# A change to a kernel

A Trainium2 kernel in raw Bass. Each change is traced through the code before it is run; then its result is given, and at the end why.

## The inputs

The reference program's inputs, by name, type and shape:

~~~text
x: float32 [2, 512, 512]
ctx_768: float32 [2, 8192, 384]
L0_xattn_Wq: float32 [512, 512]
L0_xattn_bq: float32 [512]
L0_xattn_Wk: float32 [384, 512]
L0_xattn_bk: float32 [512]
L0_xattn_Wv: float32 [384, 512]
L0_xattn_bv: float32 [512]
L0_xattn_W1: float32 [512, 1024]
L0_xattn_b1: float32 [1024]
L0_xattn_W2: float32 [1024, 512]
L0_xattn_b2: float32 [512]
L0_attn_ln1_g: float32 [512]
L0_attn_ln1_b: float32 [512]
L0_attn_ln2_g: float32 [512]
L0_attn_ln2_b: float32 [512]
L0_attn_rms_w: float32 [512]
L0_attn_in_proj_w: float32 [512, 1024]
L0_attn_conv_w: float32 [512, 4]
L0_attn_conv_b: float32 [512]
L0_attn_x_proj_w: float32 [512, 96]
L0_attn_dt_proj_w: float32 [64, 512]
L0_attn_dt_proj_b: float32 [512]
L0_attn_A_log: float32 [512, 16]
L0_attn_D_param: float32 [512]
L0_attn_out_proj_w: float32 [512, 512]
L0_attn_ffn_w1: float32 [512, 2048]
L0_attn_ffn_b1: float32 [2048]
L0_attn_ffn_w2: float32 [2048, 512]
L0_attn_ffn_b2: float32 [512]
L0_ffn_W_fc: float32 [2048, 512]
L0_ffn_b_fc: float32 [2048]
L0_ffn_A_fc: float32 [16, 512]
L0_ffn_B_fc: float32 [2048, 16]
L0_ffn_W_proj: float32 [512, 2048]
L0_ffn_b_proj: float32 [512]
L0_ffn_A_proj: float32 [16, 2048]
L0_ffn_B_proj: float32 [512, 16]
~~~

## The kernel

This version passes the check below. Parts that the changes do not touch are left out, as marked.

~~~python
from contextlib import ExitStack
import numpy as np
import concourse.bass as bass
from concourse import mybir
P = 128
F32 = mybir.dt.float32
F32R = mybir.dt.float32r
ALU = mybir.AluOpType
ACT = mybir.ActivationFunctionType
AX = mybir.AxisListType
NB = 2
NTOK = 512
NT = NTOK // P
D = 512
KD = D // P
SEQ = 8192
CD = 384
KC = CD // P
NH = 16
HD = D // NH
HG = P // HD
NG = NH // HG
CH = 1024
NCH = SEQ // CH
MT = CH // P
BLK = CH // 512
SCALE = 1.0 / float(np.sqrt(HD))
HE = HD + 1
VE = 2 * HE
F1 = 2 * D
F2 = 4 * D
NS = 16
RK = 64
TAPS = 4
LR = 16
LORA_SCALE = 2.0
QMAX = 127.0
MAGIC = float(3 << 22)
LOWEST = -3.0e38
EPS = 1e-5
PAIRS = NH * MT // 2
SPG = PAIRS // NG
A_UNITS = NT * BLK
A_AHEAD = SPG + 5
LO_POOL = 640
WORK_BANKS = 2
SB_BANK = 2
O_BANK = 6
SIDE_BANK = 7
SIDE_AT = {0: ("K", 0), KC: ("K", 1), 2 * KC: ("V", 0), 3 * KC: ("V", 1)}
SIDE_AHEAD = 2
M_STEP = 13
P_SLOTS = 3
T_LAG = 8
LEAD_SIDE = [(kind, g, i) for kind, g in (("K", 0), ("V", 0), ("V", 1), ("K", 1)) for i in range(2)]
def slot_of(u):
    return 1 if u == PAIRS - 1 else u % P_SLOTS
def slot_age(u):
    return next(d for d in range(1, PAIRS) if slot_of((u - d) % PAIRS) == slot_of(u))
PV_CREDIT = 4
def step_units(last):
    steps = []
    for u in range(PAIRS):
        g, j = divmod(u, SPG)
        before, after, side, rows = [], [], None, None
        of = g + SIDE_AHEAD
        if j < 4 * KC and (not last or of < NG):
            kind, i = SIDE_AT[j // KC * KC]
            side = ((kind, of, i), j % KC)
        if j == M_STEP and (not last or g + 1 < NG):
            rows = ("M", g + 1, 0)
        if u % 4 == 0 and u >= T_LAG:
            before.append(("T", (u - T_LAG) // 4, 0))
        n = 2 * (u + A_AHEAD)
        for where, m in ((before, n), (after, n + 1)):
            if not last or m < NH * A_UNITS:
                where.append(("A", m // A_UNITS, m % A_UNITS))
        steps.append((before, after, side, rows))
    tail = [("T", NH - 2, 0), ("T", NH - 1, 0)]
    return steps, tail
def positions(steps, tail):
    work = [x for before, after, _, _ in steps for x in before + after] + tail
    side = []
    for _, _, part, rows in steps:
        if rows:
            side.append(rows)
        if part and part[1] == KC - 1:
            side.append(part[0])
    return {x: i for i, x in enumerate(work)}, {x: i for i, x in enumerate(side)}
LEAD_A = [("A", n // A_UNITS, n % A_UNITS) for n in range(2 * A_AHEAD)]
LEAD_IN = LEAD_SIDE + LEAD_A[:HG * A_UNITS + 4] + [("M", 0, 0)] + LEAD_A[HG * A_UNITS + 4:]
BODY, LAST = step_units(False), step_units(True)
LEAD_POS = {x: i for i, x in enumerate(LEAD_A)}, {x: i for i, x in enumerate(LEAD_SIDE + [("M", 0, 0)])}
BODY_POS, LAST_POS = positions(*BODY), positions(*LAST)
LEAD_N, BODY_N, LAST_N = ([len(q) for q in p] for p in (LEAD_POS, BODY_POS, LAST_POS))
ALL_N = [LEAD_N[q] + (NCH - 1) * BODY_N[q] + LAST_N[q] for q in range(2)]
assert LEAD_N[0] % WORK_BANKS == 0 and BODY_N[0] % WORK_BANKS == 0 and ALL_N[0] % WORK_BANKS == 0
STAGES = [("ln_q_T", NT), ("q", KD), ("att_T", NT), ("xw1", F1 // P), ("xw2", NT), ("rms_T", NT),
          ("xz", 2 * KD), ("dbc", 1), ("dt", KD), ("ssm", KD), ("mix_out", NT), ("ln2_T", NT),
          ("ffn1", F2 // P), ("ffn2", NT), ("ln3_T", NT), ("lora1", 1), ("fc", F2 // P), ("lora2", 1),
          ("proj", NT)]
UNIT = {}
DENSE_PER = 0
for _name, _n in STAGES:
    UNIT[_name] = DENSE_PER
    DENSE_PER += _n
DENSE_USES = [len(range(i, DENSE_PER, 8)) for i in range(8)]
SIGNALS = [w for w in range(DENSE_PER) if not UNIT["ssm"] <= w < UNIT["ssm"] + KD]
READY_USES = [sum(w % 8 == i for w in SIGNALS) for i in range(8)]
READY_AT = {w: sum(v % 8 == w % 8 and v <= w for v in SIGNALS) for w in SIGNALS}
NORM_PER = 5 * NT
VCH_PER = 86
N_SQRT = 6
N_BARRIERS = 6
def emit(nc, t_in, out, stop=None):
    with ExitStack() as ctx:
        def sem(name):
            return ctx.enter_context(nc.semaphore(name))
        def sb(name, shape, dt=F32, c=ctx):
            return c.enter_context(nc.sbuf_tensor(name, shape, dt))
        wfc_q = nc.dram_tensor("wfc_q", (P, KD * F2), F32, kind="Internal").ap()
        wproj_q = nc.dram_tensor("wproj_q", (P, KD * F2), F32, kind="Internal").ap()
        bc_rows = nc.dram_tensor("bc_rows", (2 * NS * NTOK,), F32, kind="Internal").ap()
# ... lines 124 to 136 left out
        s_bar = sem("s_bar")
        s_x = sem("s_x")
        s_wq = sem("s_wq")
        s_var = sem("s_var")
        s_std = sem("s_std")
        s_ready = [sem(f"s_ready{i}") for i in range(8)]
        s_free = [sem(f"s_free{i}") for i in range(8)]
        s_norm = sem("s_norm")
        s_qsplit = sem("s_qsplit")
        s_qs = [sem(f"s_qs{g}") for g in range(NG)]
        s_ctx = sem("s_ctx")
        s_work = sem("s_work")
        s_wfree = sem("s_wfree")
        s_side = sem("s_side")
        s_sfree = sem("s_sfree")
        s_kvh = sem("s_kvh")
        s_ks = [sem(f"s_ks{g}") for g in range(NG)]
        s_fin = sem("s_fin")
        s_dm = sem("s_dm")
        s_nm = sem("s_nm")
        s_mrow = [sem(f"s_mrow{g}") for g in range(NG)]
        s_alpha = sem("s_alpha")
        s_resc = sem("s_resc")
# ... lines 160 to 185 left out
        ps = ctx.enter_context(nc.psum_tensor("ps", [P, 8, 512], F32))
# ... lines 187 to 196 left out
        COL = {}
        at = 0
# ... lines 199 to 202 left out
        def col(n, i=0):
            return cols[:, COL[n][0] + i:COL[n][0] + i + 1]
        def bank(w):
            return ps[:, w % 8, :]
# ... lines 207 to 211 left out
        qs = sb("qs", [P, NH, NTOK], F32R, att)
        Oacc = sb("Oacc", [P, NH * NT, HE], c=att)
# ... lines 214 to 219 left out
        QH = sb("QH", [P, KD, NTOK], F32R, qscope)
        QL = sb("QL", [P, KD, NTOK], F32R, qscope)
        qscope.close()
        ks = sb("ks", [P, NH, CH], F32R, att)
        KH = sb("KH", [P, CH], F32R, att)
        KL = sb("KL", [P, CH], F32R, att)
        cT = sb("cT", [P, KC, CH], c=att)
        V = sb("V", [P, NG, MT * HG, VE], F32R, att)
# ... lines 228 to 268 left out
        BC = sb("BC", [P, 2, NS, NTOK], c=mscope)
# ... lines 270 to 286 left out
        block = ctx.enter_context(nc.Block())
        def carry(eng):
            eng.sem_inc(s_carry)
        def barrier(eng, b, n):
            carry(eng)
            eng.drain().then_inc(s_bar, 1)
            eng.wait_ge(s_bar, b * (5 * N_BARRIERS) + 5 * (n + 1))
            carry(eng)
        def unit_ready(eng, b, w):
            eng.wait_ge(s_ready[w % 8], b * READY_USES[w % 8] + READY_AT[w])
        def unit_free(eng, b, w):
            eng.wait_ge(s_free[w % 8], b * DENSE_USES[w % 8] + (w // 8 + 1))
        def unit_emptied(eng, b, w):
            eng.wait_ge(s_free[w % 8], b * DENSE_USES[w % 8] + (w // 8 + 2))
        class Place:
            def __init__(self, b, c, last):
                self.b, self.last = b, last
                self.k = b * NCH + c
                self.steps, self.tail = LAST if last else BODY
                self.pos = LAST_POS if last else BODY_POS
                self.base = [b * ALL_N[q] + (c * BODY_N[q] + LEAD_N[q]) for q in range(2)]
                self.groups = b * (NCH * NG) + c * NG
                self.heads = b * (NCH * NH) + c * NH
            def work(self, x):
                return self.base[0] + (self.pos[0][x] + 1)
            def side(self, x):
                return self.base[1] + (self.pos[1][x] + 1)
            def work_bank(self, x):
                return ps[:, self.pos[0][x] % WORK_BANKS, :]
        def keys_stacked(eng, at, g):
            eng.wait_ge(s_ks[g % NG], (at.k + (g // NG + 1)) * (48 * HG))
        class LeadIn(Place):
            def __init__(self, b):
                super().__init__(b, 0, False)
                self.pos, self.base = LEAD_POS, [b * n for n in ALL_N]
        def chunks(eng, b, run):
            with eng.Fori(0, NCH - 1) as c:
                run(Place(b, c, False))
            run(Place(b, NCH - 1, True))
        @block.sync
        def _(sp):
            for name, dst in (("Wk", Wk[:]), ("Wv", Wv[:])):
                sp.dma_start(dst, t_in[name].rearrange("(k p) n -> p k n", p=P)).then_inc(s_small, 16)
            sp.dma_start(cols[:, 0:COL["eps"][0]], t_in["cols"]).then_inc(s_small, 16)
            sp.dma_start(negA[:], t_in["A_log"].rearrange("(k p) n -> p k n", p=P)).then_inc(s_small, 16)
            for i, name in enumerate(("W_fcT", "W_projT")):
                sp.dma_start(qw[i][:].rearrange("p (k n) -> p k n", k=t_in[name].shape[0] // P),
                             t_in[name].rearrange("(k p) n -> p k n", p=P)).then_inc(s_qw[i], 16)
            for i, dst in enumerate((wfc_q, wproj_q)):
                sp.wait_ge(s_quant, i + 1)
                sp.dma_start(dst, qw[i][:]).then_inc(s_qstored[i], 16)
            for i in range(2):
                sp.wait_ge(s_qstored[i], 16)
            with sp.Fori(0, NB) as b:
                barrier(sp, b, 0)
                sp.dma_start(xin[:], t_in["x"][bass.ds(b, 1)].rearrange("b (t p) d -> p (b t) d", p=P)
                             ).then_inc(s_x, 16)
                sp.dma_start(Wq[:], t_in["Wq"].rearrange("(k p) n -> p k n", p=P)).then_inc(s_wq, 16)
                for g in range(NG):
                    unit_emptied(sp, b, UNIT["q"] + g)
                    for j in range(HG):
                        hi = QH[j * HD:(j + 1) * HD, g, :].bitcast(F32)
                        lo = QL[j * HD:(j + 1) * HD, g, :].bitcast(F32)
                        for r, src in enumerate((hi, hi, lo)):
                            sp.dma_start(qs[r * HD:(r + 1) * HD, g * HG + j, :].bitcast(F32), src).then_inc(s_qs[g], 16)
                for g in range(NG):
                    sp.wait_ge(s_qs[g], b * 16 * 3 * HG + 16 * 3 * HG)
                barrier(sp, b, 1)
                def stack_keys(at, g, x):
                    sp.wait_ge(s_sfree, at.side(x) + 1)
                    for j in range(HG):
                        hi = KH[j * HD:(j + 1) * HD, :].bitcast(F32)
                        lo = KL[j * HD:(j + 1) * HD, :].bitcast(F32)
                        for r, src in enumerate((hi, lo, hi)):
                            sp.dma_start(ks[r * HD:(r + 1) * HD, g * HG + j, :].bitcast(F32), src
                                         ).then_inc(s_ks[g], 16)
                def max_rows(at, g, x):
                    sp.wait_ge(s_sfree, at.side(x) + 1)
                    for r, src in enumerate((Th, Tl)):
                        sp.dma_start(qs[3 * HD + r:3 * HD + r + 1, g * HG:(g + 1) * HG, :]
                                     .rearrange("o j n -> o (j n)").bitcast(F32), src[:].bitcast(F32)
                                     ).then_inc(s_mrow[g], 16)
                def load_context(c):
                    sp.dma_start(cT[:], t_in["ctxT"][bass.ds(b, 1), :, bass.ds(c * CH, CH)]
                                 .rearrange("b (k p) m -> p (b k) m", p=P)).then_inc(s_ctx, 16)
# ... lines 372 to 375 left out
                def chunk(at, c):
                    for g in range(NG):
                        if not at.last or g + 2 < NG:
                            stack_keys(at, (g + 2) % NG, ("K", g + 2, 1))
                        if g == 1 and not at.last:
                            sp.wait_ge(s_side, at.side(("V", 3, 1)))
                            load_context(c + 1)
                        if not at.last or g + 1 < NG:
                            max_rows(at, (g + 1) % NG, ("M", g + 1, 0))
                with sp.Fori(0, NCH - 1) as c:
                    chunk(Place(b, c, False), c)
                chunk(Place(b, NCH - 1, True), NCH - 1)
                barrier(sp, b, 2)
                sp.dma_start(x_res[:], t_in["x"][bass.ds(b, 1)].rearrange("b (t p) d -> p (b t) d", p=P)
# ... lines 390 to 409 left out
                sp.dma_start(wB[:].rearrange("p (k n) -> p k n", k=F2 // P),
                             t_in["ffn_w2"].rearrange("(k p) n -> p k n", p=P)).then_inc(s_w["f2"], 16)
                for name, dst in (("A_fcT", lAf), ("A_projT", lAp)):
                    sp.dma_start(dst[:], t_in[name].rearrange("(k p) n -> p k n", p=P)).then_inc(s_w["fc"], 16)
                for name, dst in (("B_fcT", lBf), ("B_projT", lBp)):
                    sp.dma_start(dst[:], t_in[name]).then_inc(s_w["fc"], 16)
                unit_ready(sp, b, UNIT["ffn1"] + F2 // P - 1)
                sp.dma_start(wA[:], wfc_q).then_inc(s_w["fc"], 16)
# ... lines 418 to 425 left out
        def _(pool):
            pool.memset(ident[:], 0.0).then_inc(s_ident, 1)
            pool.wait_ge(s_ident, 1)
            pool.affine_select(out=ident[:], in_=ident[:], compare_op=ALU.not_equal, fill=1.0, base=0,
                               pattern=[[-1, P]], channel_multiplier=1).then_inc(s_ident, 1)
            for i in range(2):
                pool.wait_ge(s_absmax, i + 1)
                pool.partition_all_reduce(qstat[:, i, 1:2], qstat[:, i, 0:1], P,
                                          bass.bass_isa.ReduceOp.max).then_inc(s_allmax, 1)
            with pool.Fori(0, NB) as b:
                barrier(pool, b, 0)
                barrier(pool, b, 1)
                def rescale(at, of, g):
                    pool.wait_ge(s_alpha, at.groups + (of + 1))
                    r = slice(g * HG * NT, (g + 1) * HG * NT)
                    pool.tensor_tensor(Oacc[:, r, :], Oacc[:, r, :],
                                       al[:].unsqueeze(2).broadcast_to([P, HG * NT, HE]),
                                       ALU.mult).then_inc(s_resc, 1)
                    pool.wait_ge(s_resc, at.groups + (of + 1))
                def low_halves(at, u):
                    pool.wait_ge(s_hi, at.k * PAIRS + (u + 1))
                    i = slot_of(u)
                    pool.tensor_tensor(pl[:, i, 0:LO_POOL], pf[:, i, 0:LO_POOL],
                                       ph[:, i, 0:LO_POOL].bitcast(F32), ALU.subtract
                                       ).then_inc(s_lo_pool, 1)
                def add_out(at, x):
                    pool.wait_ge(s_wfree, at.work(x) + WORK_BANKS)
                    h = x[1]
                    r = slice(h * NT, (h + 1) * NT)
                    pool.tensor_tensor(Oacc[:, r, :], Oacc[:, r, :],
                                       osum[:, h % 2, :].rearrange("p (t e) -> p t e", t=NT),
                                       ALU.add).then_inc(s_oacc, 1)
                def chunk(at):
                    for u in range(PAIRS):
                        if u > 0:
                            low_halves(at, u - 1)
                        before, _, _, rows = at.steps[u]
                        for x in before:
                            if x[0] == "T":
                                add_out(at, x)
                        if rows:
                            rescale(at, rows[1], rows[1] % NG)
                    low_halves(at, PAIRS - 1)
                    for x in at.tail:
                        add_out(at, x)
                rescale(LeadIn(b), 0, 0)
                carry(pool)
                chunks(pool, b, chunk)
                barrier(pool, b, 2)
                barrier(pool, b, 3)
                for i in range(16):
                    e, q = divmod(i, 4)
                    if i == 0:
                        pool.wait_ge(s_bc, b * 16 + 16)
                    if q == 0:
                        pool.wait_ge(s_delta, b * KD + (e + 1))
                    if i >= 2:
                        pool.wait_ge(s_ysum, b * 16 + (i - 1))
                    pool.tensor_tensor(bx[:, i % 2, :, :], BC[:, 0, 4 * q:4 * q + 4, :],
                                       dx[:, e, :].unsqueeze(1).broadcast_to([P, 4, NTOK]),
                                       ALU.mult).then_inc(s_bx, 1)
                barrier(pool, b, 4)
                barrier(pool, b, 5)
        @block.vector
        def _(dve):
# ... lines 491 to 496 left out
            dve.wait_ge(s_wfree, WORK_BANKS)
            dve.memset(stats[:, 0, 0:1], 0.0).then_inc(s_sfree, 1)
            dve.wait_ge(s_sfree, 1)
            pre = 0
            for i in range(2):
                dve.wait_ge(s_qw[i], 16)
                dve.tensor_reduce(qstat[:, i, 0:1], qw[i][:], AX.X, ALU.max,
                                  apply_absolute_value=True).then_inc(s_absmax, 1)
            for i in range(2):
                dve.wait_ge(s_allmax, i + 1)
# ... lines 507 to 521 left out
            with dve.Fori(0, NB) as b:
                n = [0]
                def link(ins):
                    n[0] += 1
                    ins.then_inc(s_vch, 1)
                    dve.wait_ge(s_vch, b * VCH_PER + n[0])
                def empties(ins, w):
                    ins.then_inc(s_free[w % 8], 1)
                    unit_emptied(dve, b, w)
                roots = [0]
                def layernorm(src, dst, gain=None, shift=None, rms=False, signal=None):
                    for t in range(NT):
                        last = dve.bn_stats(stats[:, t, :], src[:, t, :])
                    link(last)
                    carry(dve)
                    for t in range(NT):
                        last = dve.bn_aggr(mv[:, t, :], stats[:, t, :])
                    link(last)
                    if rms:
                        link(dve.tensor_tensor(msq[:], mv[:, :, 0], mv[:, :, 0], ALU.mult))
                        link(dve.tensor_tensor(mv[:, :, 1], mv[:, :, 1], msq[:], ALU.add))
                    dve.tensor_scalar(msq[:], mv[:, :, 1], 0.0, None, ALU.add).then_inc(s_var, 1)
                    roots[0] += 1
                    dve.wait_ge(s_std, b * N_SQRT + roots[0])
                    link(dve.reciprocal(std[:], std[:]))
                    for t in range(NT):
                        r = std[:, t:t + 1]
                        if rms:
                            last = dve.scalar_tensor_tensor(dst[:, t, :], src[:, t, :], r, gain, ALU.mult,
                                                            ALU.mult)
                        else:
                            last = dve.tensor_scalar(dst[:, t, :], src[:, t, :], mv[:, t, 0:1], r,
                                                     ALU.subtract, ALU.mult)
                            if gain is not None:
                                link(last)
                                link(dve.tensor_tensor(dst[:, t, :], dst[:, t, :], gain, ALU.mult))
                                last = dve.tensor_tensor(dst[:, t, :], dst[:, t, :], shift, ALU.add)
                        if signal is not None:
                            last.then_inc(signal, 1)
                        else:
                            link(last)
                def turned(stage, dst):
                    for t in range(NT):
                        unit_ready(dve, b, UNIT[stage] + t)
                        w = UNIT[stage] + t
                        empties(dve.tensor_copy(dst[:, :, t * P:(t + 1) * P],
                                                bank(w).rearrange("p (k n) -> p k n", k=KD)), w)
                barrier(dve, b, 0)
                dve.memset(Oacc[:], 0.0)
                dve.memset(m_run[:], LOWEST)
                dve.memset(qs[3 * HD:P, :, :].bitcast(F32), 0.0)
                dve.wait_ge(s_x, b * 16 + 16)
                layernorm(xin, xq, signal=s_norm)
                turned("ln_q_T", xqT)
                for g in range(KD):
                    w = UNIT["q"] + g
                    unit_ready(dve, b, w)
                    dve.tensor_scalar(QH[:, g, :], bank(w), col("bq", g), None, ALU.add
                                      ).then_inc(s_qsplit, 1)
                    dve.wait_ge(s_qsplit, b * NG + (g + 1))
                    dve.scalar_tensor_tensor(QL[:, g, :], bank(w), col("bq", g), QH[:, g, :].bitcast(F32),
                                             ALU.add, ALU.subtract).then_inc(s_free[w % 8], 1)
                barrier(dve, b, 1)
                link(dve.memset(ks[3 * HD:P, :, :].bitcast(F32), 0.0))
                link(dve.memset(ks[3 * HD:3 * HD + 2, :, :].bitcast(F32), 1.0))
                link(dve.memset(V[:, :, :, HD:HE].bitcast(F32), 1.0))
                link(dve.memset(V[:, :, :, VE - 1:VE].bitcast(F32), 0.0))
                def empty_side(at, x):
                    dve.wait_ge(s_side, at.side(x))
                    src = ps[:, SIDE_BANK, :]
                    if x[0] == "K":
                        if x[1] > 0:
                            keys_stacked(dve, at, x[1] - 1)
                        part = slice(x[2] * 512, (x[2] + 1) * 512)
                        dve.tensor_scalar(KH[:, part], src, col("bk", x[1] % NG), None, ALU.add
                                          ).then_inc(s_kvh, 1)
                        dve.wait_ge(s_kvh, kv_count(at, x))
                        dve.scalar_tensor_tensor(KL[:, part], src, col("bk", x[1] % NG),
                                                 KH[:, part].bitcast(F32), ALU.add, ALU.subtract
                                                 ).then_inc(s_sfree, 1)
                    elif x[0] == "V":
                        v = V[:, x[1] % NG, x[2] * 16:(x[2] + 1) * 16, :]
                        src = src.rearrange("p (m d) -> p m d", d=HD)
                        dve.tensor_copy(v[:, :, 0:HD], src).then_inc(s_kvh, 1)
                        dve.wait_ge(s_kvh, kv_count(at, x))
                        dve.tensor_tensor(v[:, :, HE:HE + HD], src, v[:, :, 0:HD].bitcast(F32),
                                          ALU.subtract).then_inc(s_sfree, 1)
                    else:
                        rows = src[0:HG * NT, 0:P]
                        dve.tensor_copy(Th[:], rows).then_inc(s_mhalf, 1)
                        dve.wait_ge(s_mhalf, at.groups + (x[1] + 1))
                        dve.tensor_tensor(Tl[:], rows, Th[:].bitcast(F32), ALU.subtract
                                          ).then_inc(s_sfree, 1)
                def kv_count(at, x):
                    if x in LEAD_SIDE and at.pos is LEAD_POS:
                        return at.groups * 4 + (LEAD_SIDE.index(x) + 1)
                    return at.groups * 4 + (4 * x[1] + 2 * (x[0] == "V") + x[2] + 1)
                def empty(at, x):
                    dve.wait_ge(s_work, at.work(x))
                    src = at.work_bank(x)
                    if x[0] == "A":
                        t, i = divmod(x[2], BLK)
                        dve.tensor_reduce(pm[:, x[1] % HG * NT + t, i:i + 1], src, AX.X, ALU.max
                                          ).then_inc(s_wfree, 1)
                        if x[1] % HG == HG - 1 and x[2] == A_UNITS - 1:
                            new_max(at, x)
                    else:
                        if x[1] >= 2:
                            dve.wait_ge(s_oacc, at.heads + (x[1] - 1))
                        dve.tensor_reduce(osum[:, x[1] % 2, :].rearrange("p (t e) -> p t e", t=NT),
                                          src[:, 0:NT * VE].rearrange("p (t a e) -> p t e a", t=NT, a=2),
                                          AX.X, ALU.add).then_inc(s_wfree, 1)
                def new_max(at, x):
                    of = x[1] // HG
                    n_fin = (at.groups + of) * 3
                    def fin_link(ins, i):
                        ins.then_inc(s_fin, 1)
                        dve.wait_ge(s_fin, n_fin + i)
# ... lines 640 to 643 left out
                    fin_link(dve.tensor_tensor(mn[:], mc[:], m_run[:, r], ALU.max), 2)
                    dve.tensor_scalar(nm[:], mn[:], -1.0, None, ALU.mult).then_inc(s_nm, 1)
                    dve.tensor_tensor(dm[:], m_run[:, r], mn[:], ALU.subtract).then_inc(s_dm, 1)
                    dve.wait_ge(s_dm, at.groups + (of + 1))
                    fin_link(dve.tensor_copy(m_run[:, r], mn[:]), 3)
                def low_halves(at, u):
                    dve.wait_ge(s_hi, at.k * PAIRS + (u + 1))
                    i = slot_of(u)
                    dve.tensor_tensor(pl[:, i, LO_POOL:], pf[:, i, LO_POOL:],
                                      ph[:, i, LO_POOL:].bitcast(F32), ALU.subtract
                                      ).then_inc(s_lo_dve, 1)
# ... lines 655 to 770 left out
        def _(act):
# ... lines 772 to 777 left out
            with act.Fori(0, NB) as b:
                roots = [0]
                def root():
                    act.wait_ge(s_var, b * N_SQRT + (roots[0] + 1))
                    act.activation(std[:], msq[:], ACT.Sqrt, bias=col("eps")).then_inc(s_std, 1)
                    roots[0] += 1
# ... lines 784 to 787 left out
                def shrink(at, of):
                    act.wait_ge(s_dm, at.groups + (of + 1))
                    act.activation(al[:], dm[:], ACT.Exp, scale=SCALE).then_inc(s_alpha, 1)
                def take_out(at, h):
                    act.wait_ge(s_pv, at.k * PAIRS + (PV_CREDIT + 4 * (h + 1)))
                    act.copy(ot[:, h % 2, :], ps[0:VE, O_BANK, :]).then_inc(s_ot, 1)
                def chunk(at):
                    for u in range(PAIRS):
# ... lines 796 to 860 left out
        def _(pe):
# ... lines 862 to 864 left out
            with pe.Fori(0, NB) as b:
                tiles = [0]
                def turn(stage, src, base):
                    for t in range(NT):
                        w = UNIT[stage] + t
                        pe.wait_ge(s_norm, b * NORM_PER + (base + t + 1))
                        unit_free(pe, b, w)
                        for f in range(KD):
                            last = pe.transpose(bank(w)[:, f * P:(f + 1) * P], src[:, t, f * P:(f + 1) * P],
                                                ident[:])
                        last.then_inc(s_ready[w % 8], 1)
                def turned(base):
                    unit_emptied(pe, b, base + NT - 1)
                def product(w, pairs):
                    unit_free(pe, b, w)
                    for i, (lhsT, rhs) in enumerate(pairs):
                        m = lhsT.free_size()
                        last = pe.matmul(bank(w)[0:m, 0:rhs.free_size()], lhsT, rhs, start=(i == 0),
                                         stop=(i == len(pairs) - 1))
                    last.then_inc(s_ready[w % 8], 1)
                barrier(pe, b, 0)
                turn("ln_q_T", xq, 0)
                turned(UNIT["ln_q_T"])
                pe.wait_ge(s_wq, b * 16 + 16)
                for g in range(KD):
                    product(UNIT["q"] + g, [(Wq[:, f, g * P:(g + 1) * P], xqT[:, f, :]) for f in range(KD)])
                barrier(pe, b, 1)
                def fill_side(at, x, parts):
                    dst = ps[:, SIDE_BANK, :]
                    g, i = x[1] % NG, x[2]
                    if parts[0] == 0:
                        pe.wait_ge(s_sfree, at.side(x))
                        if x[0] == "K" and i == 0:
                            pe.wait_ge(s_ctx, (at.k + (x[1] // NG + 1)) * 16)
                    if x[0] == "K":
                        for f in parts:
                            last = pe.matmul(dst, Wk[:, f, g * P:(g + 1) * P],
                                             cT[:, f, i * 512:(i + 1) * 512], start=(f == 0),
                                             stop=(f == KC - 1))
                    else:
                        for k in range(4 * parts[0], 4 * parts[-1] + 4):
                            m, f = divmod(k, KC)
                            n = 4 * i + m
                            last = pe.matmul(dst[:, m * P:(m + 1) * P], cT[:, f, n * P:(n + 1) * P],
                                             Wv[:, f, g * P:(g + 1) * P], start=(f == 0),
                                             stop=(f == KC - 1))
                    if parts[-1] == KC - 1:
                        last.then_inc(s_side, 1)
                def turn_maxima(at, x):
                    pe.wait_ge(s_sfree, at.side(x))
                    pe.wait_ge(s_nm, at.groups + (x[1] + 1))
                    pe.transpose(ps[0:HG * NT, SIDE_BANK, 0:P], nm[:], ident[:]).then_inc(s_side, 1)
                def fill(at, x):
                    pe.wait_ge(s_wfree, at.work(x))
                    dst = at.work_bank(x)
                    if x[0] == "A":
                        h = x[1] % NH
                        t, i = divmod(x[2], BLK)
                        if h % HG == 0 and x[2] == 0:
                            keys_stacked(pe, at, x[1] // HG)
                        last = pe.matmul(dst, qs[0:3 * HD, h, t * P:(t + 1) * P],
                                         ks[0:3 * HD, h, i * 512:(i + 1) * 512], start=True, stop=True)
                    else:
                        pe.wait_ge(s_ot, at.heads + (x[1] + 1))
                        for t in range(NT):
                            last = pe.transpose(dst[:, t * VE:(t + 1) * VE],
                                                ot[:, x[1] % 2, t * P:(t + 1) * P], ident[0:VE, 0:VE])
                    last.then_inc(s_work, 1)
                def scores(at, u):
                    h, j = divmod(u, MT // 2)
                    if j == 0 and h % HG == 0:
                        pe.wait_ge(s_mrow[h // HG], at.k * 32 + 32)
                    pe.wait_ge(s_exp, at.k * PAIRS + (u + 1))
                    for i in range(2):
                        m = 2 * j + i
                        last = pe.matmul(ps[:, SB_BANK + 2 * (u % 2) + i, :],
                                         ks[:, h, m * P:(m + 1) * P], qs[:, h, :], start=True, stop=True)
                    last.then_inc(s_sb, 1)
                def values(at, u):
                    h, j = divmod(u, MT // 2)
                    if j == 0 and h >= 1:
                        pe.wait_ge(s_ot, at.heads + h)
                    pe.wait_ge(s_hi, at.k * PAIRS + (u + 1))
                    pe.wait_ge(s_lo_pool, at.k * PAIRS + (u + 1))
                    pe.wait_ge(s_lo_dve, at.k * PAIRS + (u + 1))
                    for i in range(2):
                        for p in (ph, pl):
                            last = pe.matmul(ps[0:VE, O_BANK, :],
                                             V[:, h // HG, (2 * j + i) * HG + h % HG, :],
                                             p[:, slot_of(u), i * NTOK:(i + 1) * NTOK],
                                             start=(j == 0 and i == 0 and p is ph),
                                             stop=(j == MT // 2 - 1 and i == 1 and p is pl))
                    last.then_inc(s_pv, 1)
                def chunk(at):
                    for u in range(PAIRS):
                        before, after, side, rows = at.steps[u]
                        if rows:
                            turn_maxima(at, rows)
                        for x in before:
                            fill(at, x)
                        scores(at, u)
                        if u >= 2:
                            values(at, u - 2)
                        for x in after:
                            fill(at, x)
                        if side:
                            fill_side(at, side[0], [side[1]])
                    values(at, PAIRS - 2)
                    values(at, PAIRS - 1)
                    for x in at.tail:
                        fill(at, x)
                for x in LEAD_IN:
                    if x[0] == "A":
                        fill(LeadIn(b), x)
                    elif x[0] == "M":
                        turn_maxima(LeadIn(b), x)
                    else:
                        fill_side(LeadIn(b), x, range(KC))
                carry(pe)
                chunks(pe, b, chunk)
                barrier(pe, b, 2)
                turn("att_T", tn, NT)
                turned(UNIT["att_T"])
                pe.wait_ge(s_w["w1"], b * 16 + 16)
                for m in range(F1 // P):
                    product(UNIT["xw1"] + m, [(xw1[:, f, m * P:(m + 1) * P], tT[:, f, :]) for f in range(KD)])
                pe.wait_ge(s_w["w2"], b * 16 + 16)
                unit_emptied(pe, b, UNIT["xw1"] + F1 // P - 1)
# ... lines 993 to 1006 left out
                for i in range(16):
# ... lines 1008 to 1012 left out
                    for s in range(4):
                        last = pe.matmul(bank(w), ident[:], bx[:, i % 2, s, :], start=(q == 0 and s == 0),
                                         stop=(q == 3 and s == 3))
                    last.then_inc(s_ysum, 1)
                pe.wait_ge(s_y, b * KD + KD)
# ... lines 1018 to 1051 left out
def kernel(**inputs):
# ... lines 1053 to 1056 left out
    def arr(n):
        return _np.ascontiguousarray(inputs[n])
    def columns(v):
        return v.reshape(-1, P).T
    def spread(*vs):
        return _np.ascontiguousarray(_np.broadcast_to(_np.stack(vs), (P, len(vs), vs[0].shape[0])))
    conv_w = arr("L0_attn_conv_w").reshape(KD, P, TAPS).transpose(1, 0, 2).reshape(P, KD * TAPS)
    data = {
        "x": arr("x"),
        "ctxT": _np.ascontiguousarray(arr("ctx_768").transpose(0, 2, 1)),
        "Wq": arr("L0_xattn_Wq"), "Wk": arr("L0_xattn_Wk"), "Wv": arr("L0_xattn_Wv"),
        "W1": arr("L0_xattn_W1"), "W2": arr("L0_xattn_W2"),
        "cols": _np.concatenate([columns(arr("L0_xattn_bq")), columns(arr("L0_xattn_bk")),
# ... lines 1070 to 1084 left out
    for name, a in data.items():
        a = _np.ascontiguousarray(a)
        arrays[f"in_{name}"] = a
        t_in[name] = nc.dram_tensor(f"in_{name}", a.shape, _mybir.dt.from_np(a.dtype), kind="ExternalInput").ap()
    out = nc.dram_tensor("out_0", (NB, NTOK, D), F32, kind="ExternalOutput").ap()
# ... lines 1090 to 1093 left out
~~~

## The check

Each version is built for the chip and then run in the instruction-level simulator with its race detector on. The run must end, and the outputs must be finite and agree with the reference within bounds. A version can fail by a data race, a semaphore race, a deadlock, NaN or inf, wrong values, a read of memory that it has not written, or a refusal by the build. The simulator fills memory that was never written with NaN and refuses most reads of bytes that still belong to an earlier tile.

## Change 1, to the kernel above

~~~diff
--- before.py
+++ after.py
@@ -26,6 +26,7 @@
 BLK = CH // 512
 SCALE = 1.0 / float(np.sqrt(HD))
 HE = HD + 1
+SROWS = 3 * HD + 2
 VE = 2 * HE
 F1 = 2 * D
 F2 = 4 * D
@@ -53,6 +54,7 @@
 P_SLOTS = 3
 T_LAG = 8
 LEAD_SIDE = [(kind, g, i) for kind, g in (("K", 0), ("V", 0), ("V", 1), ("K", 1)) for i in range(2)]
+LEAD_BANKS = O_BANK, SIDE_BANK
 def slot_of(u):
     return 1 if u == PAIRS - 1 else u % P_SLOTS
 def slot_age(u):
@@ -69,12 +71,12 @@
             side = ((kind, of, i), j % KC)
         if j == M_STEP and (not last or g + 1 < NG):
             rows = ("M", g + 1, 0)
-        if u % 4 == 0 and u >= T_LAG:
-            before.append(("T", (u - T_LAG) // 4, 0))
         n = 2 * (u + A_AHEAD)
         for where, m in ((before, n), (after, n + 1)):
             if not last or m < NH * A_UNITS:
                 where.append(("A", m // A_UNITS, m % A_UNITS))
+        if u % 4 == 0 and u >= T_LAG:
+            before.append(("T", (u - T_LAG) // 4, 0))
         steps.append((before, after, side, rows))
     tail = [("T", NH - 2, 0), ("T", NH - 1, 0)]
     return steps, tail
@@ -88,7 +90,8 @@
             side.append(part[0])
     return {x: i for i, x in enumerate(work)}, {x: i for i, x in enumerate(side)}
 LEAD_A = [("A", n // A_UNITS, n % A_UNITS) for n in range(2 * A_AHEAD)]
-LEAD_IN = LEAD_SIDE + LEAD_A[:HG * A_UNITS + 4] + [("M", 0, 0)] + LEAD_A[HG * A_UNITS + 4:]
+LEAD_IN = (LEAD_SIDE[:6] + LEAD_A[:4] + LEAD_SIDE[6:7] + LEAD_A[4:8] + LEAD_SIDE[7:]
+           + LEAD_A[8:HG * A_UNITS + 4] + [("M", 0, 0)] + LEAD_A[HG * A_UNITS + 4:])
 BODY, LAST = step_units(False), step_units(True)
 LEAD_POS = {x: i for i, x in enumerate(LEAD_A)}, {x: i for i, x in enumerate(LEAD_SIDE + [("M", 0, 0)])}
 BODY_POS, LAST_POS = positions(*BODY), positions(*LAST)
@@ -109,7 +112,7 @@
 READY_USES = [sum(w % 8 == i for w in SIGNALS) for i in range(8)]
 READY_AT = {w: sum(v % 8 == w % 8 and v <= w for v in SIGNALS) for w in SIGNALS}
 NORM_PER = 5 * NT
-VCH_PER = 86
+VCH_PER = 82
 N_SQRT = 6
 N_BARRIERS = 6
 def emit(nc, t_in, out, stop=None):
@@ -143,7 +146,9 @@
         s_free = [sem(f"s_free{i}") for i in range(8)]
         s_norm = sem("s_norm")
         s_qsplit = sem("s_qsplit")
-        s_qs = [sem(f"s_qs{g}") for g in range(NG)]
+        s_qs = sem("s_qs")
+        s_ones = sem("s_ones")
+        s_zero = sem("s_zero")
         s_ctx = sem("s_ctx")
         s_work = sem("s_work")
         s_wfree = sem("s_wfree")
@@ -311,6 +316,13 @@
                 return self.base[0] + (self.pos[0][x] + 1)
             def side(self, x):
                 return self.base[1] + (self.pos[1][x] + 1)
+            def side_bank(self, x):
+                lead = self.pos is LEAD_POS and x[0] != "M"
+                return LEAD_BANKS[self.pos[1][x] % 2] if lead else SIDE_BANK
+            def side_free(self, eng, x):
+                w = self.pos[1][x]
+                eng.wait_ge(s_sfree, self.base[1] + (w if self.pos is LEAD_POS and 0 < w < len(LEAD_SIDE)
+                                                     else w + 1))
             def work_bank(self, x):
                 return ps[:, self.pos[0][x] % WORK_BANKS, :]
         def keys_stacked(eng, at, g):
@@ -344,13 +356,13 @@
                 sp.dma_start(Wq[:], t_in["Wq"].rearrange("(k p) n -> p k n", p=P)).then_inc(s_wq, 16)
                 for g in range(NG):
                     unit_emptied(sp, b, UNIT["q"] + g)
-                    for j in range(HG):
-                        hi = QH[j * HD:(j + 1) * HD, g, :].bitcast(F32)
-                        lo = QL[j * HD:(j + 1) * HD, g, :].bitcast(F32)
-                        for r, src in enumerate((hi, hi, lo)):
-                            sp.dma_start(qs[r * HD:(r + 1) * HD, g * HG + j, :].bitcast(F32), src).then_inc(s_qs[g], 16)
-                for g in range(NG):
-                    sp.wait_ge(s_qs[g], b * 16 * 3 * HG + 16 * 3 * HG)
+                for j in range(HG):
+                    hi = QH[j * HD:(j + 1) * HD, :, :].bitcast(F32)
+                    lo = QL[j * HD:(j + 1) * HD, :, :].bitcast(F32)
+                    for r, src in enumerate((hi, hi, lo)):
+                        dst = qs[r * HD:(r + 1) * HD, :, :].rearrange("p (g j) n -> p g j n", j=HG)
+                        sp.dma_start(dst[:, :, j, :].bitcast(F32), src).then_inc(s_qs, 16)
+                sp.wait_ge(s_qs, b * (16 * 3 * HG) + 16 * 3 * HG)
                 barrier(sp, b, 1)
                 def stack_keys(at, g, x):
                     sp.wait_ge(s_sfree, at.side(x) + 1)
@@ -434,7 +446,15 @@
                                           bass.bass_isa.ReduceOp.max).then_inc(s_allmax, 1)
             with pool.Fori(0, NB) as b:
                 barrier(pool, b, 0)
+                pool.memset(Oacc[:], 0.0).then_inc(s_zero, 1)
+                pool.wait_ge(s_zero, b + 1)
                 barrier(pool, b, 1)
+                constants = [(V[:, :, :, HD:HE], 1.0), (V[:, :, :, VE - 1:VE], 0.0)]
+                constants += [(ks[3 * HD:SROWS, g * HG:(g + 1) * HG, :], 1.0) for g in range(NG)]
+                for i, (dst, value) in enumerate(constants):
+                    pool.memset(dst.bitcast(F32), value).then_inc(s_ones, 1)
+                    pool.wait_ge(s_ones, b * (2 + NG) + (i + 1))
+                    carry(pool)
                 def rescale(at, of, g):
                     pool.wait_ge(s_alpha, at.groups + (of + 1))
                     r = slice(g * HG * NT, (g + 1) * HG * NT)
@@ -459,10 +479,10 @@
                     for u in range(PAIRS):
                         if u > 0:
                             low_halves(at, u - 1)
-                        before, _, _, rows = at.steps[u]
-                        for x in before:
+                        for x in at.steps[u][0]:
                             if x[0] == "T":
                                 add_out(at, x)
+                        rows = at.steps[u - 1][3] if u > 0 else None
                         if rows:
                             rescale(at, rows[1], rows[1] % NG)
                     low_halves(at, PAIRS - 1)
@@ -567,9 +587,7 @@
                         empties(dve.tensor_copy(dst[:, :, t * P:(t + 1) * P],
                                                 bank(w).rearrange("p (k n) -> p k n", k=KD)), w)
                 barrier(dve, b, 0)
-                dve.memset(Oacc[:], 0.0)
                 dve.memset(m_run[:], LOWEST)
-                dve.memset(qs[3 * HD:P, :, :].bitcast(F32), 0.0)
                 dve.wait_ge(s_x, b * 16 + 16)
                 layernorm(xin, xq, signal=s_norm)
                 turned("ln_q_T", xqT)
@@ -582,13 +600,9 @@
                     dve.scalar_tensor_tensor(QL[:, g, :], bank(w), col("bq", g), QH[:, g, :].bitcast(F32),
                                              ALU.add, ALU.subtract).then_inc(s_free[w % 8], 1)
                 barrier(dve, b, 1)
-                link(dve.memset(ks[3 * HD:P, :, :].bitcast(F32), 0.0))
-                link(dve.memset(ks[3 * HD:3 * HD + 2, :, :].bitcast(F32), 1.0))
-                link(dve.memset(V[:, :, :, HD:HE].bitcast(F32), 1.0))
-                link(dve.memset(V[:, :, :, VE - 1:VE].bitcast(F32), 0.0))
                 def empty_side(at, x):
                     dve.wait_ge(s_side, at.side(x))
-                    src = ps[:, SIDE_BANK, :]
+                    src = ps[:, at.side_bank(x), :]
                     if x[0] == "K":
                         if x[1] > 0:
                             keys_stacked(dve, at, x[1] - 1)
@@ -890,10 +904,10 @@
                     product(UNIT["q"] + g, [(Wq[:, f, g * P:(g + 1) * P], xqT[:, f, :]) for f in range(KD)])
                 barrier(pe, b, 1)
                 def fill_side(at, x, parts):
-                    dst = ps[:, SIDE_BANK, :]
+                    dst = ps[:, at.side_bank(x), :]
                     g, i = x[1] % NG, x[2]
                     if parts[0] == 0:
-                        pe.wait_ge(s_sfree, at.side(x))
+                        at.side_free(pe, x)
                         if x[0] == "K" and i == 0:
                             pe.wait_ge(s_ctx, (at.k + (x[1] // NG + 1)) * 16)
                     if x[0] == "K":
@@ -911,7 +925,7 @@
                     if parts[-1] == KC - 1:
                         last.then_inc(s_side, 1)
                 def turn_maxima(at, x):
-                    pe.wait_ge(s_sfree, at.side(x))
+                    at.side_free(pe, x)
                     pe.wait_ge(s_nm, at.groups + (x[1] + 1))
                     pe.transpose(ps[0:HG * NT, SIDE_BANK, 0:P], nm[:], ident[:]).then_inc(s_side, 1)
                 def fill(at, x):
@@ -938,7 +952,8 @@
                     for i in range(2):
                         m = 2 * j + i
                         last = pe.matmul(ps[:, SB_BANK + 2 * (u % 2) + i, :],
-                                         ks[:, h, m * P:(m + 1) * P], qs[:, h, :], start=True, stop=True)
+                                         ks[0:SROWS, h, m * P:(m + 1) * P], qs[0:SROWS, h, :],
+                                         start=True, stop=True)
                     last.then_inc(s_sb, 1)
                 def values(at, u):
                     h, j = divmod(u, MT // 2)
@@ -961,8 +976,12 @@
                         if rows:
                             turn_maxima(at, rows)
                         for x in before:
-                            fill(at, x)
+                            if x[0] == "A":
+                                fill(at, x)
                         scores(at, u)
+                        for x in before:
+                            if x[0] == "T":
+                                fill(at, x)
                         if u >= 2:
                             values(at, u - 2)
                         for x in after:
@@ -980,6 +999,7 @@
                         turn_maxima(LeadIn(b), x)
                     else:
                         fill_side(LeadIn(b), x, range(KC))
+                pe.wait_ge(s_ones, b * (2 + NG) + (2 + NG))
                 carry(pe)
                 chunks(pe, b, chunk)
                 barrier(pe, b, 2)
~~~

### Trace

1. The hunks in order.
- `SROWS = 98` and `LEAD_BANKS = (6, 7)` are new names.
- `step_units` puts T behind the first A in `before`.
- `LEAD_IN` moves side units 6 and 7 in among the A units.
- `VCH_PER` goes from 86 to 82.
- `s_qs` becomes one semaphore; `s_ones` and `s_zero` are new.
- `side_bank` and `side_free` are added.
- The q stacking becomes 12 DMAs in place of 48.
- Pool clears `Oacc` and writes the constants in `V` and `ks`.
- Pool's rescale moves one step later.
- DVE loses six memsets, and `empty_side` takes its bank from `side_bank`.
- PE: `fill_side` and `turn_maxima` use the new helpers, scores contract 98 rows, T goes after `scores`, and a wait on `s_ones` precedes the chunks.

2. q stacking. `QH[j*32:(j+1)*32, :, :]` is [32, 4, 512]. `dst[:, :, j, :]`, from (g j) with j=4, is [32, 4, 512] and names head 4g+j, as the old index did. Partitions sit in dim 0 on both sides. Is a wait lost? The four `unit_emptied` calls still precede all DMAs, and each `s_free` increment comes from the QL write, which follows the `s_qsplit` wait for QH. Count: 4·3·16 = 192 per b. The wait is b·192+192, so 192 and then 384. It is the full total, so a mixture of partial completions cannot meet it early. `barrier(sp, b, 1)` follows.

3. DVE link count. The removed linked memsets are two on `ks` and two on `V`, four in all: 86−4 = 82. The removed `Oacc` and `qs` memsets carried no link, so 82 agrees.

4. `Oacc`. Pool writes it between barriers 0 and 1, the interval in which DVE wrote it. `att` was open when `Oacc` was made and stays open while the `qscope` tensors are live, so those do not share its bytes. The first printed reader is Pool's own `rescale(LeadIn(b), 0, 0)`, after the `s_zero` wait at b+1 and barrier 1.

5. Are rows 96 to 127 of `qs` now read unwritten? A units read `qs[0:3*HD]`, rows 0..95. Scores read 0:98. Rows 96 and 97 of group g come from `max_rows`, two DMAs of 16 on `s_mrow[g]`, and PE waits for `at.k * 32 + 32` at the group's first head. The lead-in call for group 0 is in left-out lines, but the passing code already waits on that same count. Rows 98..127 have no printed reader left. In `ks`, rows 0..95 are stacked by DMA and 96..97 get 1.0. The old product had q rows 96, 97 times 1.0 and zeros beyond, so the sum is the same.

6. Constants. Pool makes 2+NG = 6 increments of `s_ones` per b. Its own waits are 6b+1..6b+6, and PE waits for 6b+6 before `chunks`. The lead-in A units read `ks` rows 0..95 only, and no lead-in unit on PE reads `V`. Does Pool collide with DVE in `V`? DVE writes columns 0..31 and 33..64; Pool writes 32 and 65 (`VE - 1`). Those are different 4-byte words. The `ks` DMAs write other partitions. Old bytes of QH and QL under `ks` or `V` are finished by barrier 1, since SP waited for 192. Pool touches SBUF only, and the fp32 memsets are ordinary ones; start partition 96 is what DVE used.

7. Lead-in banks, from `s_sfree` = base+1 with w counting side units.
- w=0 waits base+1, bank 6. w=1 waits base+1, bank 7: both are free.
- w=2 waits base+2, which is unit 0 emptied, bank 6. That is right.
- w=5 waits base+5, unit 3 emptied, bank 7. w=7 waits base+7, unit 5 emptied, bank 7.
- M is w=8: it waits base+9, so all eight are emptied, and uses bank 7. DVE's `side_bank` gives it 7 as well.

So PE writes one bank while DVE reads the other, which avoids the same-bank collision the Trainium skill's PSUM page warns of. In the body `self.pos is LEAD_POS` is false, hence w+1 and bank 7 as before.

8. Can bank 6 still hold K1 part 0 when `values` starts? The first `values(at, 0)` is in step 2 of chunk 0, after PE passed M's wait for base+9. Before the lead-in, the dense uses of bank 6 end at barrier 1. ACT's `take_out` reads bank 6 only within chunks.

9. Lead-in order. A_UNITS=8 and A_AHEAD=21, so 42 A units. The order is sides 0..5, A0..3, side 6, A4..7, side 7, A8..35, M, A36..41. The side order still matches `LEAD_POS` and `kv_count`. A0 waits for the keys of group 0, whose DMA needs `s_sfree` base+3, that is unit 1 emptied; PE already filled it. A32 waits for group 1, which needs side 7 emptied; PE issued side 7 before A8. K1 at DVE waits for stack 0, available after unit 1. `new_max` for group 0 follows A31, before M. DVE's lead-in loop is left out; with `LEAD_IN`, as on PE, its order matches and no cycle forms. The other engines' left-out lead-in lines are not guessed at.

10. T order in the chunk. At u=8 the work list reads A n, T0, A n+1. PE fills A, runs scores, fills T, runs values, fills the second A: the same order. Position i waits base+i+1, against a start of 2, so position i−2 is emptied; bank i%2 holds. Step 12 has T1 and step 60 has T13; the tail holds T14 and T15. In the last chunk missing A units drop from the list alike for PE and the positions. `add_out` uses the same positions.

11. Does T behind `scores(u)` make a cycle? T at u=4h+8 needs `s_ot` for head h, which needs values through 4h+3, issued in step 4h+5. `scores(4h+8)` waits on `s_exp`, an earlier exponent; its left-out production already had to run without work of step u. Pool at step u has done `low_halves(u-1)` before `add_out`, and needs nothing later. DVE's wait for `s_oacc` names head h−2, added eight steps earlier. With DVE's chunk left out, none of the printed waits points forward.

12. Pool's rescale. Rows appear at u=13, 29, 45, 61; Pool now acts at 14, 30, 46, 62. `add_out` is at multiples of 4, so none is crossed. At 62 group 0 of the next chunk is rescaled; its heads 0..3 were added at 8..20, and head 0 of the next chunk comes later. Could `al` be overwritten first? `new_max` ends A index 32·of+31, at u=16·of−6: 10, 26, 42, 58. Rescale at 14 precedes Pool's low half 14, which `values(14)` awaits in PE step 16, before PE fills the A units leading to 26. The chain through `s_lo_pool`, `s_work` and `s_dm` orders it. Part of `new_max` is left out, and this does not rest on it.

13. Operands. The score matmul has both operands on partitions 0..97, K=98, M=128, N=512, one bank. `V` units still reuse start flags sequentially within a bank, and the first `values` of a head has start=True over its own output. Semaphores: four removed and three added.

14. Weighing. No printed line yields a fault. The riskiest new access is bank 6 shared by lead-in projections and `values`, closed by `at.side_free(pe, x)` in `turn_maxima` at base+9. Next are the Pool-written ones, closed by `pe.wait_ge(s_ones, b * (2 + NG) + (2 + NG))`. The remaining doubt lies in the left-out DVE and ACT loops. The forecast is that the version passes.

Verdict before the run: it passes the check (chance of passing: 88 in 100).

### Result

The version passed the check.

## Why change 1 passed

A near version failed with a data race:

~~~text
RaceCondition: Serialization hazard (Pool instruction with Q7 core 6 writing SBUF partitions 96-111 then Pool instruction with Q7 core 0 writing SBUF partitions 96-111): the earlier instruction is Pool instruction #13 and engine Pool is only synchronized with Pool instructions through #11 when the current instruction issues; two Q7 cores both reading, or both writing, the same 16 SBUF partitions at the same time can corrupt data and hang the Pool engine (seen on trn2 hardware). Make the Pool engine wait for the earlier instruction's completion before it issues the current one.
Earlier instruction:
[cut]
~~~

From that version to this one:

~~~diff
--- before.py
+++ after.py
@@ -450,9 +450,10 @@
                 pool.wait_ge(s_zero, b + 1)
                 barrier(pool, b, 1)
-                pool.memset(V[:, :, :, HD:HE].bitcast(F32), 1.0).then_inc(s_ones, 1)
-                pool.memset(V[:, :, :, VE - 1:VE].bitcast(F32), 0.0).then_inc(s_ones, 1)
-                for g in range(NG):
-                    pool.memset(ks[3 * HD:SROWS, g * HG:(g + 1) * HG, :].bitcast(F32), 1.0
-                                ).then_inc(s_ones, 1)
+                constants = [(V[:, :, :, HD:HE], 1.0), (V[:, :, :, VE - 1:VE], 0.0)]
+                constants += [(ks[3 * HD:SROWS, g * HG:(g + 1) * HG, :], 1.0) for g in range(NG)]
+                for i, (dst, value) in enumerate(constants):
+                    pool.memset(dst.bitcast(F32), value).then_inc(s_ones, 1)
+                    pool.wait_ge(s_ones, b * (2 + NG) + (i + 1))
+                    carry(pool)
                 def rescale(at, of, g):
                     pool.wait_ge(s_alpha, at.groups + (of + 1))
~~~

The easiest place to break was the new run of Pool memsets after barrier 1. The two on `V` start at partition 0, so Q7 core 6 writes partitions 96-111. The four on `ks[3 * HD:SROWS, ...]` start at partition 96 (3·32) and cover 96 and 97; cores are counted from the operand's start, so core 0 writes there. Different bytes do not help: the rule, stated by the message, is that two cores must not both write the same 16 partitions at once.

The near version issued all six memsets with increments on `s_ones` but no Pool wait between them. Its message names core 6 then core 0, both writing 96-111, with Pool instruction #13 not yet waited for. The pair is likely the second `V` memset and the first `ks` memset.

This version keeps them apart with `pool.wait_ge(s_ones, b * (2 + NG) + (i + 1))` inside the loop: 6b+1 to 6b+6, one per memset. The last also separates the `ks` writes from the later full-height `rescale`. The Trainium skill's GPSIMD page agrees that consecutive Pool instructions are no barrier between cores and that a completion wait is needed; its own example is a stale read. PE's wait on `s_ones` protects only the readers. In the old kernel these constants were DVE memsets, so no Q7 core was involved.

On a chip. No chip run of this version is shown, and a pass in the simulator leaves that open.

The trace in hindsight. The forecast was right. Step 6 decided the case only in part: it recorded "Its own waits are 6b+1..6b+6", which is the protecting fact, but did not ask which Q7 core serves partition 96. Its remark that "start partition 96 is what DVE used" is true and says nothing about Pool's core mapping. Step 14 then credited PE's wait, which does not order Pool's memsets with each other. Step 4 on the life of `att`, step 9 on DVE's lead-in loop and step 11 on the exponent rested on left-out lines; the pass settles these for the simulator.

To carry over. When writes move to Pool, compare the start partitions of neighbouring Pool instructions: if different Q7 cores would serve the same 16 partitions, look for a wait on the earlier instruction's completion between them, even where the bytes differ.
